# A change to a kernel

A Trainium2 kernel in raw Bass. Each change is traced through the code before it is run; then its result is given, and at the end why.

## The inputs

From the reference program:

~~~python
kernel_name = 'mk_adj_ffn_d2_adj_r2_13e86f'
~~~

The reference program's inputs, by name, type and shape:

~~~text
x: float32 [128, 128, 128]
adj: int32 [128, 128]
L0_gnn_W: float32 [128, 128]
L0_gnn_a: float32 [256, 1]
L0_ffn_gamma: float32 [128]
L0_ffn_beta: float32 [128]
L0_ffn_Wr: float32 [128, 8]
L0_ffn_br: float32 [8]
L0_ffn_W1: float32 [8, 128, 256]
L0_ffn_b1: float32 [8, 256]
L0_ffn_W2: float32 [8, 256, 128]
L0_ffn_b2: float32 [8, 128]
L1_gnn_W: float32 [128, 128]
L1_gnn_a: float32 [256, 1]
L1_ffn_router_w: float32 [32, 128]
L1_ffn_router_b: float32 [32]
L1_ffn_W1: float32 [32, 128, 32]
L1_ffn_b1: float32 [32, 32]
L1_ffn_W2: float32 [32, 32, 128]
L1_ffn_b2: float32 [32, 128]
~~~

## The kernel

This version passes the check below. Parts that the changes do not touch are left out, as marked.

~~~python
from contextlib import ExitStack
import concourse.bass as bass
from concourse import mybir
F32 = mybir.dt.float32
BF16 = mybir.dt.bfloat16
I32 = mybir.dt.int32
U32 = mybir.dt.uint32
ALU = mybir.AluOpType
ACT = mybir.ActivationFunctionType
AX = mybir.AxisListType
P = 128
NGRAPH = 128
G = 4
T = G * P
NG = NGRAPH // G
NTOK = NGRAPH * P
E0, H0 = 8, 256
E1, H1 = 32, 32
EPS = 1e-5
SLOPE = (0.2, 0.01)
MASKED = -(2.0 ** 100)
REGION = NTOK + 2 * P
NB = (E0 * (E0 - 1) // 2, E1)
NTILE = (NTOK // P + NB[0] - 1, NTOK // P + NB[1])
QUADS = NTILE[1] // 4
SECOND = {i: i - 2 for i in range(3, QUADS + 2)}
SECOND[1] = 0
DUMMY = (NB[0] // 2 * REGION, NB[1] // 2 * REGION)
ROW = 132
WLO, WHI, RS, ID = 128, 129, 130, 131
RA = ROW
NOWHERE = 1 << 20
EW = H0 + 2
PW = 2 * EW
VW = H1 + 1 + P
XW = P + 1
TWOS = [(t, 2) for t in range(0, NTILE[0] - 1, 2)] + [(t, 1) for t in range(NTILE[0] // 2 * 2, NTILE[0])]
OF_TILE = [(j, t - a) for j, (a, k) in enumerate(TWOS) for t in range(a, a + k)]
NX, NS, ND = 7, 10, 4
APART = 6
def first_of_two(n):
    return 0 if n % NS < (n - APART) % NS else 1
BATCH = [[(2 * b, 2) for b in range(NG // 2)] for l in range(2)]
ORDER = [(l * NG + g, k) for l in range(2) for g, k in BATCH[l]]
OF_GROUP = {g + d: b for b, (g, k) in enumerate(ORDER) for d in range(k)}
LAST = {g + k - 1: b for b, (g, k) in enumerate(ORDER)}
def parts(b):
    g, k = ORDER[b]
    i = g % NG + k - 1 + 6
    if k < 4:
        return i, i, i, i + 1
    return (i, i + 1, i + 2, i + 3) if i < NG - 1 else (i, i + 1, i + 1, i + 2)
PART = [[{parts(b)[p]: b for b in range(len(ORDER)) if ORDER[b][0] // NG == l} for p in range(4)] for l in range(2)]
RB = 4 * G
LOGITS = (T - G * E0, T - G * E1)
def program(nc, x, adj, W_0, a_0, gamma, beta, Wr, br, W1_0, b1_0, W2_0, b2_0,
            W_1, a_1, rw, rb, W1_1, b1_1, W2_1, b2_1, out):
    with ExitStack() as ctx:
        def sb(name, shape, dt=F32):
            return ctx.enter_context(nc.sbuf_tensor(name, shape, dt))
        sems = {}
        def sem(name):
            if name not in sems:
                sems[name] = ctx.enter_context(nc.semaphore(name))
            return sems[name]
        def after(eng, name, n, per=1, k=None):
            if n >= 0:
                eng.wait_ge(sem(name), per * n + (per if k is None else k))
        bank = [ctx.enter_context(nc.psum_tensor(f"bank{i}", [P, T], F32)) for i in range(8)]
        TP, XP, HB, SM = bank[0], bank[1], bank[4], bank[7]
        SB, AB = bank[2:4], bank[5:7]
        xs0 = nc.dram_tensor("xs0", [DUMMY[0] + P, ROW], F32, kind="Internal").ap()
        xs1 = nc.dram_tensor("xs1", [DUMMY[1] + P, ROW], F32, kind="Internal").ap()
        xs = (xs0, xs1)
        x2d = nc.dram_tensor("x2d", [NTOK, XW], F32, kind="Internal").ap()
        wpd = nc.dram_tensor("wpd", [NB[0] * P, PW], F32, kind="Internal").ap()
# ... lines 77 to 117 left out
        regf = sb("regf", [P, E1 // 2])
        first = [sb(f"first{l}", [P, NB[l] // 2, 2]) for l in range(2)]
        sgn = sb("sgn", [P, E1 // 2, 2])
        shift = sb("shift", [P, E1 // 2, 2])
        pad = sb("pad", [P, ROW])
# ... lines 123 to 144 left out
        qq = sb("qq", [P, G, P])
        staged = sb("staged", [P, NS, G, ROW + 1])
        stag = [staged[:, s, :, :] for s in range(NS)]
        lgb = sb("lgb", [P, 2 * G * E1])
# ... lines 149 to 158 left out
        ka = sb("ka", [P, RB])
        oh = sb("oh", [P, RB * NB[0]], BF16)
        base = [sb(f"base{s}", [P, E1]) for s in range(2)]
        pos = sb("pos", [P, RB * NB[0]])
        posoh = sb("posoh", [P, RB * NB[0]])
        dst = [sb(f"dst{s}", [P, RB], U32) for s in range(ND)]
        cnt = sb("cnt", [P, E1])
        cnti = sb("cnti", [P, E1], I32)
        ntsh = sb("ntsh", [P, E1], I32)
        cum = [sb(f"cum{s}", [P, 2 * E1]) for s in range(2)]
        ge = sb("ge", [P, 2, E1])
        gc = sb("gc", [P, 2, E1])
        bk = sb("bk", [P, 2])
        start = sb("start", [P, 2])
        off = sb("off", [P, 2])
        ohb = sb("ohb", [P, 2, E1])
        rb_ = sb("rb_", [P, E1])
        rbs = sb("rbs", [P, 2])
        sgs = sb("sgs", [P, 2])
        ta = sb("ta", [P, 2])
        tb = sb("tb", [P, 2])
        tc = sb("tc", [P, 2])
        td = sb("td", [P, 2])
        fillf = sb("fillf", [P, E1])
        filli = [sb(f"filli{l}", [P, E1], I32) for l in range(2)]
        tabf = [sb(f"tabf{l}", [P, 4, 2]) for l in range(2)]
        tab = [sb(f"tab{l}", [8, P], I32) for l in range(2)]
        hqT = [sb(f"hqT{s}", [H1 + 1, T]) for s in range(2)]
        with ExitStack() as early:
            def raw(name, shape, dt=F32):
                return early.enter_context(nc.sbuf_tensor(name, shape, dt))
            adj_i = raw("adj_i", [P, P], I32)
            adj_f = raw("adj_f", [P, P])
            arow = raw("arow", [P, 2, 2, P])
# ... lines 193 to 197 left out
        NXI, NW, NO = 20, 6, 14
        with ExitStack() as first_mixture:
            def fm(name, shape):
                return first_mixture.enter_context(nc.sbuf_tensor(name, shape, F32))
            xi = [fm(f"xi{s}", [P, ROW]) for s in range(NXI)]
            wt = [fm(f"wt{s}", [P, PW]) for s in range(NW)]
            xn = [fm(f"xn{s}", [P, P]) for s in range(2)]
# ... lines 205 to 212 left out
        TX = [bank[0][:, 0:P], bank[1][:, 0:P]]
        HID = [bank[2][:, :].rearrange("p (j s) -> p j s", j=4), bank[3][:, :].rearrange("p (j s) -> p j s", j=4)]
        YB = [bank[4][:, 0:2 * P], bank[5][:, 0:2 * P]]
        NXQ, NOQ, NVQ = 12, 8, 5
        xq = [sb(f"xq{s}", [P, G, ROW]) for s in range(NXQ)]
        xnq = sb("xnq", [P, G, P])
        xnqT = sb("xnqT", [P, T])
        vq = [sb(f"vq{s}", [P, G, H1 + 1]) for s in range(NVQ)]
        oq = [sb(f"oq{s}", [P, G, P]) for s in range(NOQ)]
        TQ, HQ, YQ = bank[0], bank[1:3], bank[3:5]
        def numbers(engine, ap, top):
            return nc.values_load_multi_w_load_instructions(
                ap, engines=[engine], min_val=0, max_val=top,
                skip_runtime_bounds_check_because="the table is made from counts of rows")[1]
        def column(engine, l, k, t, top):
            n = min(8, NTILE[l] - t)
            return numbers(engine, tab[l][2 * k + t // P:2 * k + t // P + 1, t % P:t % P + n], top)
        def rows_out(t):
            j = OF_TILE[t][0]
            return sem(f"x2_out{j % 8}"), 16 * sum(TWOS[a][1] for a in range(j % 8, j + 1, 8))
        vflat = vt[:, :, :].rearrange("p e c -> p (e c)")
        def g4(t):
            return t[:, :].rearrange("p (g f) -> p g f", g=G)
        block = ctx.enter_context(nc.Block())
        @block.sync
        def _(sp):
            def const(name, dst_, src):
                sp.dma_start(dst_, src).then_inc(sem(name), 16)
            def load(n):
                l, g = divmod(n, NG)
                after(sp, "x1", n - NX)
                sp.dma_start(xb[n % NX][:, :, 0:(P, XW)[l]], xg[l][g]).then_inc(sem(f"x_in{n % NX}"), 16)
            def fills(l, half):
                sp.wait_ge(sem("fill_row"), l + 1)
                for r in numbers(mybir.EngineType.SP, filli[l][0:1, 16 * half:min(16 * half + 16, NB[l])], DUMMY[l] - P):
                    sp.dma_start(xs[l][bass.ds(r, P), :], pad[:, :]).then_inc(sem(f"filled{l}"), 16)
            def scattered(l):
                for s in range(NS):
                    uses = sum(1 for n in range((l + 1) * NG) if n % NS == s)
                    sp.wait_ge(sem(f"scattered{s}"), 16 * G * uses)
                sp.wait_ge(sem(f"filled{l}"), 16 * (NB[l] + 1))
            load(0)
            const("graph_in", wraw[0][:, 0:P], W_0)
            const("graph_in", wraw[1][:, 0:P], W_1)
            for l, a in enumerate((a_0, a_1)):
                const("graph_in", arow[:, l, :, :], a.rearrange("(o k f) u -> o k (f u)", o=1, k=2).broadcast_to([P, 2, P]))
            const("adj_in", adj_i[:, :], adj)
            load(1)
            const("route_in", gcol[:, :], gamma.rearrange("(p u) -> p u", u=1))
            const("route_in", bcol[:, :], beta.rearrange("(p u) -> p u", u=1))
            const("route_in", wr_sb[:, :], Wr)
            const("route_in", brrow[:, :], br.rearrange("(u e) -> u e", u=1).broadcast_to([P, E0]))
            const("route_in", rw_row[:, :], rw)
            const("route_in", cl[1][:, :], rb.rearrange("(u e) -> u e", u=1).broadcast_to([P, E1]))
            const("w1_in", w1raw[:, :].rearrange("p (e h) -> p e h", e=E0), W1_0.rearrange("e d h -> d e h"))
            const("w1_in", b1row[:, :], b1_0.rearrange("e (c p) -> (e c) p", c=2))
            for n in range(2, NX):
                load(n)
            for c in range(2):
                const("w2_in", w2s[:, c * E0 * P:(c + 1) * E0 * P].rearrange("p (e d) -> p e d", e=E0),
                      W2_0[:, c * P:(c + 1) * P, :].rearrange("e p d -> p e d"))
            const("b2_in", b2raw[:, :], b2_0.rearrange("(u e) d -> u (e d)", u=1).broadcast_to([P, E0 * P]))
            const("v_in", v1raw[:, :].rearrange("p (e h) -> p e h", e=E1), W1_1.rearrange("e d h -> d e h"))
            sp.wait_ge(sem("vt_zero"), 1)
            const("v2_in", vt[0:H1, :, H1 + 1:VW], W2_1.rearrange("e h d -> h e d"))
            const("v2_in", vt[H1:H1 + 1, :, H1 + 1:VW], b2_1.rearrange("(u e) d -> u e d", u=1))
            sp.dma_start(vt[0:H1, :, H1], b1_1.rearrange("e h -> h e"), allow_slow_non_contiguous=True).then_inc(sem("v2_in"), 16)
            sp.wait_ge(sem("pad"), 2)
            for l in range(2):
                sp.dma_start(xs[l][DUMMY[l]:DUMMY[l] + P, :], pad[:, :]).then_inc(sem(f"filled{l}"), 16)
            pairs = [(a, b) for a in range(E0) for b in range(a + 1, E0)]
            for n in range(NX, NG):
                load(n)
                if n == NX + 1:
                    sp.wait_ge(sem("w1c"), 1)
                    sp.wait_ge(sem("spare"), 4)
                for k in range(max(2 * (n - NX - 1), 0), min(2 * (n - NX - 1) + 2, len(pairs))):
                    for h in range(2):
                        sp.dma_start(wpd[k * P:(k + 1) * P, h * EW:(h + 1) * EW],
                                     w1c[:, pairs[k][h], :]).then_inc(sem("wpd"), 16)
            fills(0, 0)
            scattered(0)
            sp.wait_ge(sem("wpd"), 16 * 2 * len(pairs))
            sp.wait_ge(sem("table"), 1)
            for t in range(NTILE[0]):
                if t >= NXI:
                    sp.wait_ge(*rows_out(t - NXI))
                if t % 8 == 0:
                    row = column(mybir.EngineType.SP, 0, 0, t, DUMMY[0])
                    wrow = column(mybir.EngineType.SP, 0, 1, t, (NB[0] - 1) * P)
                sp.dma_start(xi[t % NXI][:, :], xs0[bass.ds(row[t % 8], P), :]).then_inc(sem(f"tile_in{t % NXI}"), 16)
                after(sp, "gelu", t - NW)
                sp.dma_start(wt[t % NW][:, :], wpd[bass.ds(wrow[t % 8], P), :]).then_inc(sem(f"wt_in{t % NW}"), 16)
            for t in range(NTILE[0] - 15, NTILE[0], 2):
                sp.wait_ge(*rows_out(t))
            for n in range(NG, 2 * NG):
                load(n)
            fills(1, 0)
            scattered(1)
            sp.wait_ge(sem("table"), 2)
            for t in range(NTILE[1]):
                j, q = divmod(t, 4)
                if q == 0 and j >= NXQ:
                    sp.wait_ge(sem(f"stored{(j - NXQ) % NOQ}"), 16 * G * ((j - NXQ) // NOQ + 1))
                if t % 8 == 0:
                    row = column(mybir.EngineType.SP, 1, 0, t, DUMMY[1])
                sp.dma_start(xq[j % NXQ][:, q, :], xs1[bass.ds(row[t % 8], P), :]).then_inc(sem(f"tile_in{j % NXQ}"), 16)
            for s in range(NOQ):
                uses = sum(1 for j in range(QUADS) if j % NOQ == s)
                sp.wait_ge(sem(f"stored{s}"), 16 * G * uses)
        @block.gpsimd
        def _(pool):
# ... lines 325 to 374 left out
            pool.iota(tcoli[:, :], pattern=[[P, 2]], base=0, channel_multiplier=1)
            pool.iota(regi[:, :], pattern=[[REGION, E1 // 2]], base=0, channel_multiplier=0).then_inc(sem("iotas"), 1)
            pool.memset(onesb[:, :], 1.0).then_inc(sem("onesb"), 1)
            pool.memset(pad[:, :], 0.0).then_inc(sem("pad"), 1)
            pool.wait_ge(sem("onesb"), 1)
            pool.affine_select(out=below[:, :], in_=onesb[:, :], compare_op=ALU.is_gt, fill=0.0, base=0,
                               pattern=[[1, P]], channel_multiplier=-1)
            pool.wait_ge(sem("pad"), 1)
            pool.memset(pad[:, ID:ID + 1].bitcast(I32), NOWHERE).then_inc(sem("pad"), 1)
            pool.memset(vt[:, :, :], 0.0).then_inc(sem("vt_zero"), 1)
            def scatter(n, half):
                l, g = divmod(n, NG)
                s, b = n % NS, OF_GROUP[n]
                after(pool, "dst", b)
                after(pool, "ids", n)
                for q in (2 * half, 2 * half + 1):
                    c = (n - ORDER[b][0]) * G + q
                    pool.indirect_dma_start(out=xs[l], out_offset=bass.IndirectOffsetOnAxis(ap=dst[b % ND][:, c:c + 1], axis=0),
                                            in_=stag[s][:, q, 0:ROW], in_offset=None).then_inc(sem(f"scattered{s}"), 16)
            def graph_layer(l):
                leave = {}
                step = 0
                for g, k in BATCH[l]:
                    for d in range(k):
                        step = max(step + 1, parts(OF_GROUP[l * NG + g])[3])
                        leave[step] = g + d
                for i in range(max(leave) + 1):
                    if (0, 5)[l] <= i < NG + 5:
                        spreads(l, i)
                    if l == 0 and i == 3:
                        pool.wait_ge(sem("b2_in"), 16)
                        pool.tensor_scalar(b2s[:, :], b2raw[:, :], -1.0, None, ALU.add).then_inc(sem("b2_less"), 1)
                    if i in leave:
                        scatter(l * NG + leave[i], 0)
                        scatter(l * NG + leave[i], 1)
            graph_layer(0)
            def rows_leave(j, half):
                a, k = TWOS[j]
                after(pool, "x2_rstd", j)
                for t in range(a + half, min(a + half + 1, a + k)):
                    pool.indirect_dma_start(out=x2d, out_offset=bass.IndirectOffsetOnAxis(ap=xi[t % NXI][:, ID:ID + 1].bitcast(U32), axis=0),
                                            in_=ob[:, t % NO, :], in_offset=None, bounds_check=NTOK - 1,
                                            oob_is_err=False).then_inc(sem(f"x2_out{j % 8}"), 16)
            for j in range(len(TWOS) + 1):
# ... lines 419 to 430 left out
            graph_layer(1)
            for j in range(QUADS):
                after(pool, "oq", j)
                for q in range(4):
                    pool.indirect_dma_start(out=orow, out_offset=bass.IndirectOffsetOnAxis(
                        ap=xq[j % NXQ][:, q, ID:ID + 1].bitcast(U32), axis=0),
                        in_=oq[j % NOQ][:, q, :], in_offset=None, bounds_check=NTOK - 1,
                        oob_is_err=False).then_inc(sem(f"stored{j % NOQ}"), 16)
        @block.vector
        def _(dve):
            links = [0]
            def link(op):
                op.then_inc(sem("link"), 1)
                links[0] += 1
                dve.wait_ge(sem("link"), links[0])
            def settled():
                dve.wait_ge(sem("link"), links[0])
            def mark(op):
                op.then_inc(sem("link"), 1)
                links[0] += 1
                return op
            def stats(half, src):
                for q in range(G):
                    last = dve.bn_stats(st[:, half * G + q, :], src[:, q, 0:P])
                mark(last)
            def stats1(m):
                for q in range(G):
                    last = dve.bn_stats(st[:, q, :], stag[m % NS][:, q, 0:P])
                link(last)
                after(dve, "var_eps", m + APART - 1)
                for q in range(G):
                    last = dve.bn_aggr(mv[:, q, :], st[:, q, :])
                last.then_inc(sem("moments"), 1)
# ... lines 464 to 467 left out
                def one():
                    settled()
                    mark(dve.tensor_tensor(dm[:, own], st[:, own, 1], st[:, own, 4], ALU.subtract))
                    mark(dve.tensor_tensor(sm[:, own], st[:, own, 2], st[:, own, 5], ALU.add))
                def two():
                    settled()
                    mark(dve.scalar_tensor_tensor(qm[:, own], dm[:, own], 0.25, dm[:, own], ALU.mult, ALU.mult))
                def three():
                    settled()
                    after(dve, "var_eps", i)
                    dve.scalar_tensor_tensor(var[:, own], sm[:, own], 1.0 / P, qm[:, own], ALU.mult, ALU.add).then_inc(sem("moments"), 1)
# ... lines 479 to 496 left out
            for l in range(2):
                o = l * (P + 2)
                dve.tensor_copy(wcat[l][:, :], SM[:, o:o + P])
                dve.tensor_copy(wa1[l][:, :], SM[:, o + P:o + P + 1].broadcast_to([P, P]))
                last = dve.tensor_copy(wa2[l][:, :], SM[:, o + P + 1:o + P + 2].broadcast_to([P, P]))
            last.then_inc(sem("wcat"), 1)
            def routing_weights(part):
                if part == 0:
                    dve.wait_ge(sem("route_in"), 16 * 6)
                    link(dve.tensor_scalar(gk[:, :], gcol[:, :], (1.0 + EPS) ** -0.5, None, ALU.mult))
                    dve.tensor_scalar(wrg[:, :], wr_sb[:, :], gk[:, 0:1], None, ALU.mult).then_inc(sem("gk"), 1)
                elif part == 1:
                    dve.wait_ge(sem("rwT_ps"), 1)
# ... lines 510 to 515 left out
            def tables(part):
                if part == 1:
                    return numbers_ready()
                for s in range(2):
                    dve.memset(hqT[s][H1:H1 + 1, :], 1.0)
            def numbers_ready():
                dve.wait_ge(sem("iotas"), 1)
                dve.tensor_copy(rev[:, :], revi[:, :])
                dve.tensor_copy(iota[:, :], iotai[:, :])
                dve.tensor_copy(tcol[:, :], tcoli[:, :])
                link(dve.tensor_copy(regf[:, :], regi[:, :]))
                for l in range(2):
                    dve.tensor_copy(first[l][:, :, 0], regf[:, 0:NB[l] // 2])
                    dve.tensor_scalar(first[l][:, :, 1], regf[:, 0:NB[l] // 2], -1.0, -(REGION - 1.0), ALU.mult, ALU.add)
                dve.memset(sgn[:, :, 0], 1.0)
                dve.memset(sgn[:, :, 1], -1.0)
                dve.memset(shift[:, :, 0], 0.0)
                link(dve.memset(shift[:, :, 1], -(P - 1.0)))
            def expert_weights(part):
# ... lines 535 to 539 left out
                elif part == 3:
                    dve.wait_ge(sem("w1_in"), 16 * 2)
                    dve.tensor_scalar(w1g[:, :], w1raw[:, :], gk[:, 0:1], None, ALU.mult).then_inc(sem("w1g"), 1)
                elif part == 1:
                    dve.wait_ge(sem("b1_ps"), 1)
# ... lines 545 to 561 left out
            def residual(n):
                l = n // NG
                after(dve, "er", n)
                if n >= NS:
                    dve.wait_ge(sem(f"scattered{n % NS}"), 16 * G * (n // NS))
                to = stag[n % NS][:, :, 0:P]
                if l == 0:
                    link(dve.scalar_tensor_tensor(qq[:, :, :], ee[:, :, :], 1.0, xb[n % NX][:, :, 0:P], ALU.min, ALU.add))
                    dve.tensor_tensor(to, qq[:, :, :], rl[:, :, :], ALU.add).then_inc(sem("x1"), 1)
                else:
                    dve.tensor_tensor(to, xb[n % NX][:, :, 0:P], rl[:, :, :], ALU.add).then_inc(sem("x1"), 1)
            def scores(n):
                l = n // NG
                after(dve, "s_ps", n)
                after(dve, "exps", n - 1)
                link(dve.reduce_max(nmax[:, :], g4(SB[n % 2]), AX.X, negate=True))
                dve.scalar_tensor_tensor(nm[:, :], nmax[:, :], SLOPE[l], nmax[:, :], ALU.mult, ALU.min).then_inc(sem("nm"), 1)
            def ge3(t, k, E):
                return t[:, 0:k * G * E].rearrange("p (g e) -> p g e", e=E)
            def logits(n):
                E = (E0, E1)[n // NG]
                g, k = ORDER[OF_GROUP[n]]
                after(dve, "lg_ps", n)
                after(dve, "rstd", n + APART)
                o = (n - g) * G
                dve.tensor_tensor(ge3(lgb, k, E)[:, o:o + G, :], SM[:, LOGITS[n // NG]:LOGITS[n // NG] + G * E].rearrange("p (g e) -> p g e", g=G),
                                  stag[n % NS][:, :, RS:RS + 1].broadcast_to([P, G, E]), ALU.mult).then_inc(sem("lg"), 1)
            def wide(c, k, E):
                return c[:, 0:k * G].unsqueeze(2).broadcast_to([P, k * G, E])
            def rows(t, k, E):
                return t[:, 0:E].unsqueeze(1).broadcast_to([P, k * G, E])
            def best(src, k, E, r, m, key):
                a, c = ge3(la, k, E), ge3(lk, k, E)
                link(dve.reduce_max(m[:, 0:k * G], src, AX.X))
                link(dve.tensor_tensor(a, src, wide(m, k, E), ALU.is_ge))
                link(dve.tensor_tensor(c, a, rows(r, k, E), ALU.mult))
                link(dve.reduce_max(key[:, 0:k * G], c, AX.X))
            def first0(b, k):
                E = E0
                L = ge3(lg, k, E)
                link(dve.tensor_tensor(L, ge3(lgb, k, E), rows(cl[0], k, E), ALU.add))
                best(L, k, E, powers, ma, k1)
            def second0(b, k):
                E = E0
                L = ge3(lg, k, E)
                link(dve.tensor_tensor(ge3(la, k, E), rows(powers, k, E), wide(k1, k, E), ALU.is_equal))
                link(dve.scalar_tensor_tensor(L, ge3(la, k, E), -1e38, L, ALU.mult, ALU.add))
                best(L, k, E, powers, mb, k2)
            def pair0(b, k):
                w = k * G
                mark(dve.tensor_tensor(ka[:, 0:w], k1[:, 0:w], k2[:, 0:w], ALU.add))
                dve.tensor_tensor(sd[:, 0:w], k1[:, 0:w], k2[:, 0:w], ALU.is_gt)
                after(dve, "th", b - 1)
                mark(dve.tensor_tensor(hd[:, 0:w], ma[:, 0:w], mb[:, 0:w], ALU.subtract))
                settled()
                dve.scalar_tensor_tensor(hd[:, 0:w], sd[:, 0:w], 0.5, hd[:, 0:w], ALU.subtract, ALU.mult).then_inc(sem("hd"), 1)
                after(dve, "rank_ps", b - 1)
                dve.tensor_tensor(ge3(oh, k, NB[0]), rows(codes, k, NB[0]), wide(ka, k, NB[0]), ALU.is_equal).then_inc(sem("oh"), 1)
            def route1(b, k):
                E = E1
                link(dve.tensor_tensor(ge3(lg, k, E), ge3(lgb, k, E), rows(cl[1], k, E), ALU.add))
                best(ge3(lg, k, E), k, E, rev, ma, k1)
                after(dve, "rank_ps", b - 1)
                dve.tensor_tensor(ge3(oh, k, E), rows(rev, k, E), wide(k1, k, E), ALU.is_equal).then_inc(sem("oh"), 1)
            def places(b):
                g, k = ORDER[b]
                l, w = g // NG, k * G
                B = NB[l]
# ... lines 630 to 635 left out
                if l == 0:
                    after(dve, "th", b)
                    h = 0
                    while h < k:
                        s = (g + h) % NS
                        run = min(k - h, NS - s)
                        t = th[:, h * G:(h + run) * G].rearrange("p (r g) -> p r g", g=G)
                        dve.tensor_scalar(staged[:, s:s + run, :, WLO], t, 0.5, 0.5, ALU.mult, ALU.add)
# ... lines 644 to 647 left out
                if b >= ND:
                    for m in range(ORDER[b - ND][0], sum(ORDER[b - ND])):
                        dve.wait_ge(sem(f"scattered{m % NS}"), 16 * G * (m // NS + 1))
                with nc.allow_low_precision(reason="row numbers are whole and below 2**24"):
                    dve.reduce_sum(dst[b % ND][:, 0:w], ge3(posoh, k, B), AX.X,
                                   apply_absolute_value=True).then_inc(sem("dst"), 1)
                after(dve, "base", b)
            def tile_table(l):
                B = NB[l]
                end = base[len(BATCH[0]) % 2 if l == 0 else len(ORDER) % 2][:, 0:B]
                f = first[l][:, :, :].rearrange("p a b -> p (a b)")
                s = sgn[:, :, :].rearrange("p a b -> p (a b)")[:, 0:B]
                sh = shift[:, :, :].rearrange("p a b -> p (a b)")[:, 0:B]
                link(dve.tensor_tensor(fillf[:, 0:B], end, s, ALU.mult))
                dve.tensor_tensor(filli[l][:, 0:B], fillf[:, 0:B], sh, ALU.add).then_inc(sem("fill_row"), 1)
                link(dve.tensor_tensor(cnt[:, 0:B], end, f, ALU.subtract))
                link(dve.tensor_scalar(cnti[:, 0:B], cnt[:, 0:B], P - 1.0, None, ALU.add))
                for c in range(2):
                    dve.memset(cum[c][:, 0:E1], 0.0)
                link(dve.tensor_scalar(ntsh[:, 0:B], cnti[:, 0:B], 7, None, ALU.logical_shift_right))
                link(dve.tensor_copy(cum[0][:, E1:E1 + B], ntsh[:, 0:B]))
                for k in range(5):
                    a, d = cum[k % 2], cum[(k + 1) % 2]
                    link(dve.tensor_tensor(d[:, E1:E1 + B], a[:, E1:E1 + B], a[:, E1 - 2 ** k:E1 - 2 ** k + B], ALU.add))
                c = cum[1][:, E1:E1 + B].unsqueeze(1).broadcast_to([P, 2, B])
                link(dve.tensor_tensor(ge[:, :, 0:B], tcol[:, :].unsqueeze(2).broadcast_to([P, 2, B]), c, ALU.is_ge))
                link(dve.tensor_tensor(gc[:, :, 0:B], ge[:, :, 0:B], c, ALU.mult))
                dve.reduce_sum(bk[:, :], ge[:, :, 0:B], AX.X)
                link(dve.reduce_max(start[:, :], gc[:, :, 0:B], AX.X))
                link(dve.tensor_tensor(rb_[:, 0:B], f, s, ALU.mult))
                link(dve.tensor_tensor(rb_[:, 0:B], rb_[:, 0:B], sh, ALU.add))
                dve.tensor_tensor(off[:, :], tcol[:, :], start[:, :], ALU.subtract)
                link(dve.tensor_tensor(ohb[:, :, 0:B], iota[:, 0:B].unsqueeze(1).broadcast_to([P, 2, B]),
                                       bk[:, :].unsqueeze(2).broadcast_to([P, 2, B]), ALU.is_equal))
                dve.tensor_tensor(ge[:, :, 0:B], ohb[:, :, 0:B], rb_[:, 0:B].unsqueeze(1).broadcast_to([P, 2, B]), ALU.mult)
                link(dve.tensor_tensor(gc[:, :, 0:B], ohb[:, :, 0:B], s.unsqueeze(1).broadcast_to([P, 2, B]), ALU.mult))
                dve.reduce_sum(rbs[:, :], ge[:, :, 0:B], AX.X)
                link(dve.reduce_sum(sgs[:, :], gc[:, :, 0:B], AX.X))
                link(dve.tensor_tensor(ta[:, :], off[:, :], sgs[:, :], ALU.mult))
                link(dve.scalar_tensor_tensor(tb[:, :], ta[:, :], float(P), rbs[:, :], ALU.mult, ALU.add))
                link(dve.tensor_scalar(ta[:, :], bk[:, :], float(B), float(DUMMY[l]), ALU.is_equal, ALU.mult))
                dve.tensor_tensor(tabf[l][:, 0, :], ta[:, :], tb[:, :], ALU.add)
                link(dve.tensor_scalar(bk[:, :], bk[:, :], B - 1.0, None, ALU.min))
                last = dve.tensor_scalar(tabf[l][:, 1, :], bk[:, :], float((P, VW)[l]), None, ALU.mult)
                if l == 0:
                    link(dve.tensor_scalar(ta[:, :], bk[:, :], 7.0, None, ALU.is_ge))
                    for thr in (13.0, 18.0, 22.0, 25.0, 27.0):
                        link(dve.scalar_tensor_tensor(ta[:, :], bk[:, :], thr, ta[:, :], ALU.is_ge, ALU.add))
                    dve.tensor_scalar(tabf[0][:, 2, :], ta[:, :], float(P), None, ALU.mult)
                    link(dve.tensor_scalar(tb[:, :], ta[:, :], -0.5, 7.5, ALU.mult, ALU.add))
                    link(dve.tensor_tensor(tb[:, :], tb[:, :], ta[:, :], ALU.mult))
                    link(dve.tensor_tensor(tc[:, :], bk[:, :], tb[:, :], ALU.subtract))
                    link(dve.scalar_tensor_tensor(td[:, :], tc[:, :], 1.0, ta[:, :], ALU.add, ALU.add))
                    last = dve.tensor_scalar(tabf[0][:, 3, :], td[:, :], float(P), None, ALU.mult)
                last.then_inc(sem("tabf"), 1)
                n = 8 if l == 0 else 4
                dve.wait_ge(sem("tab_ps"), l + 1)
                dve.tensor_copy(tab[l][0:n, :], SM[0:n, 0:P]).then_inc(sem("table"), 1)
            def graph_layer(l):
                at = 0 if l == 0 else len(BATCH[0])
                for i in range(NG + 8):
                    n = l * NG + i
                    moments = ()
                    if l == 0 and i < NG + 5:
                        if i + 1 < NG:
                            dve.wait_ge(sem(f"x_in{(n + 1) % NX}"), 16 * ((n + 1) // NX + 1))
                            stats(first_of_two(n + 1), xb[(n + 1) % NX])
                        moments = spread_parts(i)
                        moments[0]()
                    if l == 0 and i == 0:
                        for part in moments[1:]:
                            part()
                        routing_weights(0)
                        expert_weights(0)
                        tables(0)
                    if i == 1:
                        scores(n - 1)
                        if l == 0:
                            for part in moments[1:]:
                                part()
                            expert_weights(3)
                            tables(1)
                    if l == 0 and 2 <= i <= 3:
                        routing_weights(i - 1)
                        expert_weights(i - 1)
                    if i == 4:
                        dve.tensor_copy(base[at % 2][:, 0:NB[l]],
                                        first[l][:, :, :].rearrange("p a b -> p (a b)")).then_inc(sem("base0"), 1)
                        after(dve, "base0", l)
                    if 0 <= i - 2 < NG:
                        weights(n - 2, moments[1:])
                    elif i > 1:
                        for part in moments[1:]:
                            part()
                    if i in PART[l][3]:
                        places(PART[l][3][i])
                    if 0 <= i - 6 < NG:
                        logits(n - 6)
                        if n - 6 in LAST:
                            after(dve, "lg", n - 6)
                    if l == 0:
                        for p, part in enumerate((first0, second0, pair0)):
                            if i in PART[0][p]:
                                b = PART[0][p][i]
                                part(b, ORDER[b][1])
                    elif i in PART[1][0]:
                        b = PART[1][0][i]
                        route1(b, ORDER[b][1])
                    if 0 < i - 1 < NG:
                        scores(n - 1)
                    if 0 <= i - 4 < NG:
                        residual(n - 4)
                        after(dve, "x1", n - 4)
                        if l == 0:
                            stats(1 - first_of_two(n - 4 + APART), stag[(n - 4) % NS])
                        else:
                            stats1(n - 4)
                tile_table(l)
            graph_layer(0)
            def scaled(t):
                dve.wait_ge(sem(f"tile_in{t % NXI}"), 16 * (t // NXI + 1))
                after(dve, "xn_ps", t - 2)
                dve.tensor_scalar(xn[t % 2][:, :], xi[t % NXI][:, 0:P], xi[t % NXI][:, RS:RS + 1], None,
                                  ALU.mult).then_inc(sem("xn"), 1)
            experts = [[], []]
            def biased(t, h):
                if t % 8 == 0:
                    experts[h] = column(mybir.EngineType.DVE, 0, 2 + h, t, (E0 - 1) * P)
                if h == 1:
                    after(dve, "biased", 2 * t)
                to, x = xr[t % 3][:, :], xi[t % NXI]
                dve.scalar_tensor_tensor(to, b2s[:, bass.ds(experts[h][t % 8], P)], x[:, (WLO, WHI)[h]:(WLO, WHI)[h] + 1],
                                         x[:, 0:P] if h == 0 else to, ALU.mult, ALU.add).then_inc(sem("biased"), 1)
# ... lines 781 to 820 left out
            for i in range(QUADS + 2):
                j = i
                if j < QUADS:
                    dve.wait_ge(sem(f"tile_in{j % NXQ}"), 16 * (len(range(j % NXQ, NTILE[0], NXI)) + 4 * (j // NXQ + 1)))
                    after(dve, "xq_ps", j - 1)
                    dve.tensor_tensor(xnq[:, :, :], xq[j % NXQ][:, :, 0:P],
                                      xq[j % NXQ][:, :, RS:RS + 1].broadcast_to([P, G, P]), ALU.mult).then_inc(sem("xnq"), 1)
                j = SECOND.get(i, -1)
                if j >= 0:
# ... lines 830 to 835 left out
        def _(act):
            act.wait_ge(sem("ident"), 1)
            act.activation(identb[:, :], ident[:, :], ACT.Copy).then_inc(sem("identb"), 1)
            def spare(k):
                after(act, "spare_ps", k)
                if k < 4:
                    act.activation(w1c[:, 2 * k:2 * k + 2, 0:H0], TP[:, :].rearrange("p (e h) -> p e h", e=2),
                                   ACT.Copy).then_inc(sem("spare"), 1)
                else:
                    act.wait_ge(sem("v2_in"), 16 * 3)
                    act.activation(vt[:, (k - 4) * 16:(k - 3) * 16, 0:H1], TP[:, :].rearrange("p (e h) -> p e h", e=16),
                                   ACT.Copy).then_inc(sem("spare"), 1)
            def graph_layer(l):
                for i in range(NG + 8):
                    n = l * NG + i
                    if 0 <= i - 1 < NG:
                        after(act, "tx_ps", n - 1)
                        after(act, "s_ps", n - 2)
                        act.activation(xT[:, :], TP[:, :], ACT.Copy).then_inc(sem("xT"), 1)
                    if l == 0 and i - 1 in PART[0][2]:
                        b = PART[0][2][i - 1]
                        after(act, "hd", b)
                        act.activation(th[:, 0:ORDER[b][1] * G], hd[:, 0:ORDER[b][1] * G], ACT.Tanh).then_inc(sem("th"), 1)
                    if 0 <= i - 2 < NG:
                        m = n - 2
                        after(act, "nm", m)
                        after(act, "pm", m - 1)
                        S = g4(SB[m % 2])
                        for q in range(G):
                            act.activation(p1[:, q, :], S[:, q, :], ACT.Exp, bias=nm[:, q:q + 1])
                            last = act.activation(p2[:, q, :], S[:, q, :], ACT.Exp, bias=nm[:, q:q + 1], scale=SLOPE[l])
                        last.then_inc(sem("exps"), 1)
                    if l == 0 and 2 <= i < 8:
                        spare(i - 2)
                    if 0 <= i - 4 < NG:
                        m = n - 4
                        after(act, "att_ps", m)
                        after(act, "rinv", m)
                        after(act, "x1", m - 1)
                        for q in range(G):
                            z = AB[m % 2][:, q * P:(q + 1) * P]
                            if l == 0:
                                act.activation(ee[:, q, :], z, ACT.Exp, scale=rinv[m % 3][:, q:q + 1])
                            last = act.activation(rl[:, q, :], z, ACT.Relu, scale=rinv[m % 3][:, q:q + 1])
                        last.then_inc(sem("er"), 1)
                    if 0 <= i - 5 < NG:
                        after(act, "x1_ps", n - 5)
                        after(act, "lg_ps", n - 6)
                        act.activation(x1T[:, :], XP[:, :], ACT.Copy).then_inc(sem("x1T"), 1)
                    if i < NG:
                        act.wait_ge(sem(f"x_in{n % NX}"), 16 * (n // NX + 1))
                        if l == 0:
                            after(act, "rstd", n)
                        after(act, "tx_ps", n - 1)
                        for q in range(G):
                            inverse = stag[n % NS][:, q, RA:RA + 1] if l == 0 else xb[n % NX][:, q, P:XW]
                            last = act.activation(xs_[:, q, :], xb[n % NX][:, q, 0:P], ACT.Copy, scale=inverse)
                        last.then_inc(sem("xn_g"), 1)
                    if 0 <= i - 1 < NG:
                        m = n - 1
                        after(act, "h_ps", m)
                        after(act, "att_ps", m - 3)
                        act.activation(hg[m % 3][:, :], HB[:, :], ACT.Copy).then_inc(sem("hg"), 1)
                    if 0 <= i - 2 < NG:
                        after(act, "pt_ps", n - 2)
                        after(act, "att_ps", n - 3)
                        act.activation(pt[:, :], XP[:, :], ACT.Copy).then_inc(sem("pt"), 1)
            def fills(l):
                act.wait_ge(sem("fill_row"), l + 1)
                for r in numbers(mybir.EngineType.Activation, filli[l][0:1, 16:NB[l]], DUMMY[l] - P):
                    act.dma_start(xs[l][bass.ds(r, P), :], pad[:, :]).then_inc(sem(f"filled{l}"), 16)
            graph_layer(0)
            fills(0)
            for t in range(NTILE[0]):
                after(act, "l1", t)
                after(act, "l2", t - 2)
                for j in range(4):
                    c = (j // 2) * EW + H0 + j % 2
                    last = act.activation(hT[t % 2][:, j, :], HID[t % 2][:, j, :], ACT.Gelu, bias=wt[t % NW][:, c:c + 1])
                last.then_inc(sem("gelu"), 1)
            graph_layer(1)
            fills(1)
            act.wait_ge(sem("table"), 2)
            act.wait_ge(sem("v2_in"), 16 * 3)
            def copies(j):
                if j % 2 == 0:
                    expert[:] = column(mybir.EngineType.Activation, 1, 1, 4 * j, (E1 - 1) * VW)
                after(act, "hq_ps", j - NVQ)
                after(act, "hqT", j - NVQ)
                for q in range(4):
                    last = act.activation(vq[j % NVQ][:, q, :], vflat[:, bass.ds(expert[4 * (j % 2) + q], H1 + 1)], ACT.Copy)
                last.then_inc(sem("vq"), 1)
            def inner(j):
                after(act, "hq_ps", j)
                after(act, "yq", j - 2)
                for q in range(4):
                    c = slice(q * P, (q + 1) * P)
                    last = act.activation(hqT[j % 2][0:H1, c], HQ[j % 2][0:H1, c], ACT.Relu, bias=vq[j % NVQ][0:H1, q, H1:H1 + 1])
                last.then_inc(sem("hqT"), 1)
            expert = []
            copies(0)
            copies(1)
            for i in range(QUADS + 1):
                if 2 <= i + 1 < QUADS:
                    copies(i + 1)
                if i < QUADS:
                    after(act, "xq_ps", i)
                    after(act, "hq_ps", i - 1)
# ... lines 944 to 949 left out
        def _(pe):
# ... lines 951 to 956 left out
            def routing_weights(part):
                if part == 0:
                    pe.wait_ge(sem("route_in"), 16 * 6)
                    pe.transpose(SM[:, 0:E1], rw_row[:, :], ident[0:E1, 0:E1]).then_inc(sem("rwT_ps"), 1)
                    return
                pe.wait_ge(sem("gk"), 1)
                pe.wait_ge(sem("rwT"), 1)
                pe.matmul(SM[:, 0:E0], cmat[:, :], wrg[:, :], start=True, stop=False, skip_group_check=True)
                pe.matmul(SM[:, E0:E0 + E1], cmat[:, :], rwT[:, :], start=False, stop=False, skip_group_check=True)
                pe.matmul(SM[:, E0 + E1:E0 + E1 + E0], bcol[:, 0:1].broadcast_to([P, P]), wr_sb[:, :], start=False, stop=True,
                          skip_group_check=True).then_inc(sem("wrc_ps"), 1)
            def first_bias(part):
                if part == 0:
                    pe.wait_ge(sem("w1_in"), 16 * 2)
                    pe.wait_ge(sem("bdiag"), 1)
                    for k in range(E0 * 2):
                        last = pe.matmul(AB[1][0:E0 * 2, 0:P], bdiag[:, k, :], w1raw[:, k * P:(k + 1) * P], start=(k == 0),
                                         stop=(k == E0 * 2 - 1))
                    last.then_inc(sem("b1_ps"), 1)
                else:
                    pe.wait_ge(sem("b1t"), 1)
                    pe.transpose(AB[1][:, P:P + E0 * 2], b1t[:, :], ident[0:E0 * 2, 0:E0 * 2]).then_inc(sem("b1_ps"), 1)
            def spare(k):
                if k < 4:
                    pe.wait_ge(sem("w1g"), 1)
                    pe.matmul(TP[:, :], cmat[:, :], w1g[:, k * T:(k + 1) * T], start=True, stop=True).then_inc(sem("spare_ps"), 1)
                else:
                    pe.wait_ge(sem("v_in"), 16)
                    pe.matmul(TP[:, :], cmat[:, :], v1raw[:, (k - 4) * T:(k - 3) * T], start=True,
                              stop=True).then_inc(sem("spare_ps"), 1)
            def turn(to, src, done):
                for q in range(G):
                    last = pe.transpose(to[:, q * P:(q + 1) * P], src[:, q, 0:P], ident[:, :])
                last.then_inc(sem(done), 1)
            def graph_layer(l):
                E = (E0, E1)[l]
                B = NB[l]
                for i in range(NG + 8):
                    n = l * NG + i
                    if 0 <= i - 1 < NG:
# ... lines 997 to 1010 left out
                        S = SB[m % 2]
# ... lines 1012 to 1136 left out
_INS = ["x", "adj", "L0_gnn_W", "L0_gnn_a", "L0_ffn_gamma", "L0_ffn_beta", "L0_ffn_Wr", "L0_ffn_br", "L0_ffn_W1",
        "L0_ffn_b1", "L0_ffn_W2", "L0_ffn_b2", "L1_gnn_W", "L1_gnn_a", "L1_ffn_router_w", "L1_ffn_router_b",
        "L1_ffn_W1", "L1_ffn_b1", "L1_ffn_W2", "L1_ffn_b2"]
def kernel(**inputs):
# ... lines 1141 to 1145 left out
    for name in _INS:
        a = np.ascontiguousarray(inputs[name])
        arrays[f"in_{name}"] = a
        args.append(nc.dram_tensor(f"in_{name}", a.shape, mybir.dt.from_np(a.dtype), kind="ExternalInput").ap())
    o = nc.dram_tensor("out", [NGRAPH, P, P], F32, kind="ExternalOutput").ap()
# ... lines 1151 to 1154 left out
~~~

## The check

Each version is built for the chip and then run in the instruction-level simulator with its race detector on. The run must end, and the outputs must be finite and agree with the reference within bounds. A version can fail by a data race, a semaphore race, a deadlock, NaN or inf, wrong values, a read of memory that it has not written, or a refusal by the build. The simulator fills memory that was never written with NaN and refuses most reads of bytes that still belong to an earlier tile. The race detector takes semaphore waits and drains, with what follows from them, as order. Queue order serves between TensorE's matmuls and transposes, except in the row-tile case below; on another engine it does not order a compute instruction's write after an earlier compute instruction's read, whatever the distance. It also counts as data races, when nothing orders them, two engines on one PSUM bank and 32-partition quadrant, reads included; two matmuls from different row tiles of one tiling mode into one bank and quadrant; and two Pool instructions in which different Q7 cores both read or both write the same 16 partitions, the cores being counted from each operand's start partition. A wait on an engine's compute instruction covers its earlier compute instructions. Most reads of SBUF or PSUM bytes last written under another tensor's name are refused, padding included.

## Change 1, to the kernel above

~~~diff
--- before.py
+++ after.py
@@ -19,7 +19,7 @@
 EPS = 1e-5
 SLOPE = (0.2, 0.01)
 MASKED = -(2.0 ** 100)
-REGION = NTOK + 2 * P
+REGION = NTOK + P
 NB = (E0 * (E0 - 1) // 2, E1)
 NTILE = (NTOK // P + NB[0] - 1, NTOK // P + NB[1])
 QUADS = NTILE[1] // 4
@@ -168,6 +168,7 @@
         cum = [sb(f"cum{s}", [P, 2 * E1]) for s in range(2)]
         ge = sb("ge", [P, 2, E1])
         gc = sb("gc", [P, 2, E1])
+        gl = sb("gl", [P, 2, E1])
         bk = sb("bk", [P, 2])
         start = sb("start", [P, 2])
         off = sb("off", [P, 2])
@@ -179,8 +180,6 @@
         tb = sb("tb", [P, 2])
         tc = sb("tc", [P, 2])
         td = sb("td", [P, 2])
-        fillf = sb("fillf", [P, E1])
-        filli = [sb(f"filli{l}", [P, E1], I32) for l in range(2)]
         tabf = [sb(f"tabf{l}", [P, 4, 2]) for l in range(2)]
         tab = [sb(f"tab{l}", [8, P], I32) for l in range(2)]
         hqT = [sb(f"hqT{s}", [H1 + 1, T]) for s in range(2)]
@@ -242,15 +241,11 @@
                 l, g = divmod(n, NG)
                 after(sp, "x1", n - NX)
                 sp.dma_start(xb[n % NX][:, :, 0:(P, XW)[l]], xg[l][g]).then_inc(sem(f"x_in{n % NX}"), 16)
-            def fills(l, half):
-                sp.wait_ge(sem("fill_row"), l + 1)
-                for r in numbers(mybir.EngineType.SP, filli[l][0:1, 16 * half:min(16 * half + 16, NB[l])], DUMMY[l] - P):
-                    sp.dma_start(xs[l][bass.ds(r, P), :], pad[:, :]).then_inc(sem(f"filled{l}"), 16)
             def scattered(l):
                 for s in range(NS):
                     uses = sum(1 for n in range((l + 1) * NG) if n % NS == s)
                     sp.wait_ge(sem(f"scattered{s}"), 16 * G * uses)
-                sp.wait_ge(sem(f"filled{l}"), 16 * (NB[l] + 1))
+                sp.wait_ge(sem(f"filled{l}"), 16)
             load(0)
             const("graph_in", wraw[0][:, 0:P], W_0)
             const("graph_in", wraw[1][:, 0:P], W_1)
@@ -279,7 +274,9 @@
             sp.dma_start(vt[0:H1, :, H1], b1_1.rearrange("e h -> h e"), allow_slow_non_contiguous=True).then_inc(sem("v2_in"), 16)
             sp.wait_ge(sem("pad"), 2)
             for l in range(2):
-                sp.dma_start(xs[l][DUMMY[l]:DUMMY[l] + P, :], pad[:, :]).then_inc(sem(f"filled{l}"), 16)
+                between = xs[l][0:P, :]
+                between = bass.AP(tensor=between.tensor, offset=between.offset, ap=[[ROW, P], [REGION * ROW, NB[l] // 2 + 1], [1, ROW]])
+                sp.dma_start(between, pad[:, :].unsqueeze(1).broadcast_to([P, NB[l] // 2 + 1, ROW])).then_inc(sem(f"filled{l}"), 16)
             pairs = [(a, b) for a in range(E0) for b in range(a + 1, E0)]
             for n in range(NX, NG):
                 load(n)
@@ -290,7 +287,6 @@
                     for h in range(2):
                         sp.dma_start(wpd[k * P:(k + 1) * P, h * EW:(h + 1) * EW],
                                      w1c[:, pairs[k][h], :]).then_inc(sem("wpd"), 16)
-            fills(0, 0)
             scattered(0)
             sp.wait_ge(sem("wpd"), 16 * 2 * len(pairs))
             sp.wait_ge(sem("table"), 1)
@@ -307,7 +303,6 @@
                 sp.wait_ge(*rows_out(t))
             for n in range(NG, 2 * NG):
                 load(n)
-            fills(1, 0)
             scattered(1)
             sp.wait_ge(sem("table"), 2)
             for t in range(NTILE[1]):
@@ -525,7 +520,7 @@
                 dve.tensor_copy(tcol[:, :], tcoli[:, :])
                 link(dve.tensor_copy(regf[:, :], regi[:, :]))
                 for l in range(2):
-                    dve.tensor_copy(first[l][:, :, 0], regf[:, 0:NB[l] // 2])
+                    dve.tensor_scalar(first[l][:, :, 0], regf[:, 0:NB[l] // 2], float(P), None, ALU.add)
                     dve.tensor_scalar(first[l][:, :, 1], regf[:, 0:NB[l] // 2], -1.0, -(REGION - 1.0), ALU.mult, ALU.add)
                 dve.memset(sgn[:, :, 0], 1.0)
                 dve.memset(sgn[:, :, 1], -1.0)
@@ -658,8 +653,6 @@
                 f = first[l][:, :, :].rearrange("p a b -> p (a b)")
                 s = sgn[:, :, :].rearrange("p a b -> p (a b)")[:, 0:B]
                 sh = shift[:, :, :].rearrange("p a b -> p (a b)")[:, 0:B]
-                link(dve.tensor_tensor(fillf[:, 0:B], end, s, ALU.mult))
-                dve.tensor_tensor(filli[l][:, 0:B], fillf[:, 0:B], sh, ALU.add).then_inc(sem("fill_row"), 1)
                 link(dve.tensor_tensor(cnt[:, 0:B], end, f, ALU.subtract))
                 link(dve.tensor_scalar(cnti[:, 0:B], cnt[:, 0:B], P - 1.0, None, ALU.add))
                 for c in range(2):
@@ -681,10 +674,14 @@
                                        bk[:, :].unsqueeze(2).broadcast_to([P, 2, B]), ALU.is_equal))
                 dve.tensor_tensor(ge[:, :, 0:B], ohb[:, :, 0:B], rb_[:, 0:B].unsqueeze(1).broadcast_to([P, 2, B]), ALU.mult)
                 link(dve.tensor_tensor(gc[:, :, 0:B], ohb[:, :, 0:B], s.unsqueeze(1).broadcast_to([P, 2, B]), ALU.mult))
+                dve.tensor_tensor(gl[:, :, 0:B], ohb[:, :, 0:B], cnt[:, 0:B].unsqueeze(1).broadcast_to([P, 2, B]), ALU.mult)
                 dve.reduce_sum(rbs[:, :], ge[:, :, 0:B], AX.X)
                 link(dve.reduce_sum(sgs[:, :], gc[:, :, 0:B], AX.X))
-                link(dve.tensor_tensor(ta[:, :], off[:, :], sgs[:, :], ALU.mult))
-                link(dve.scalar_tensor_tensor(tb[:, :], ta[:, :], float(P), rbs[:, :], ALU.mult, ALU.add))
+                link(dve.reduce_sum(tc[:, :], gl[:, :, 0:B], AX.X))
+                link(dve.tensor_scalar(tc[:, :], tc[:, :], -float(P), None, ALU.add))
+                link(dve.scalar_tensor_tensor(ta[:, :], off[:, :], float(P), tc[:, :], ALU.mult, ALU.min))
+                link(dve.tensor_tensor(ta[:, :], ta[:, :], sgs[:, :], ALU.mult))
+                link(dve.tensor_tensor(tb[:, :], ta[:, :], rbs[:, :], ALU.add))
                 link(dve.tensor_scalar(ta[:, :], bk[:, :], float(B), float(DUMMY[l]), ALU.is_equal, ALU.mult))
                 dve.tensor_tensor(tabf[l][:, 0, :], ta[:, :], tb[:, :], ALU.add)
                 link(dve.tensor_scalar(bk[:, :], bk[:, :], B - 1.0, None, ALU.min))
@@ -900,12 +897,7 @@
                         after(act, "pt_ps", n - 2)
                         after(act, "att_ps", n - 3)
                         act.activation(pt[:, :], XP[:, :], ACT.Copy).then_inc(sem("pt"), 1)
-            def fills(l):
-                act.wait_ge(sem("fill_row"), l + 1)
-                for r in numbers(mybir.EngineType.Activation, filli[l][0:1, 16:NB[l]], DUMMY[l] - P):
-                    act.dma_start(xs[l][bass.ds(r, P), :], pad[:, :]).then_inc(sem(f"filled{l}"), 16)
             graph_layer(0)
-            fills(0)
             for t in range(NTILE[0]):
                 after(act, "l1", t)
                 after(act, "l2", t - 2)
@@ -914,7 +906,6 @@
                     last = act.activation(hT[t % 2][:, j, :], HID[t % 2][:, j, :], ACT.Gelu, bias=wt[t % NW][:, c:c + 1])
                 last.then_inc(sem("gelu"), 1)
             graph_layer(1)
-            fills(1)
             act.wait_ge(sem("table"), 2)
             act.wait_ge(sem("v2_in"), 16 * 3)
             def copies(j):
~~~

### Trace

1. Hunks in order.
 - `REGION` goes from NTOK+2P = 16640 to NTOK+P = 16512. `DUMMY` becomes 14·16512 = 231168 and 16·16512 = 264192, and `xs0`, `xs1` and the `regi` iota step follow.
 - `gl` [P,2,E1] is added. `fillf` and `filli` are dropped.
 - SP `fills` is dropped, and `scattered` waits `filled{l}` at 16 instead of 16·(NB+1).
 - The static pad DMA becomes one strided DMA per layer over NB/2+1 blocks.
 - The calls `fills(0,0)` and `fills(1,0)` go.
 - `first[l][:,:,0]` gains +128.
 - `tile_table` loses the two fill ops and the `fill_row` increment. It gains `gl`, a count in `tc` and a min.
 - ACT `fills` and both of its calls go.

2. SBUF: `gl` adds 256 B per partition, while `fillf` (128 B) and two `filli` (128 B each) leave. The total falls by 128 B.

3. Semaphores. Both waits on `fill_row` were in the removed `fills` functions, and its only printed increment is removed with them. `filled{l}` now gets one DMA of 16, and `sp.wait_ge(sem(f"filled{l}"), 16)` needs exactly the full count. The ACT `fills` stood between `graph_layer(0)` and the Gelu loop, whose first line is `after(act, "l1", t)`. After layer 1 there remains `act.wait_ge(sem("table"), 2)`. So no reader loses its own wait.

4. Does a region still hold its rows? Region a covers rows a·16512 to a·16512+16511. Rows 0..127 of it are pad. The upward bin starts at +128 and the downward bin at +16511, since `first[..,1]` = -(a·16512) - 16511 and `dst` takes the absolute value. Between them are 16384 = NTOK rows, and two bins together hold at most NTOK rows, so even one bin with every token fits and misses the pads. The lines of `places` that form `pos` are left out; the up and down convention is read from `sgn`, `shift` and `cnt = end - f`.

5. Pad DMA. The destination AP is [[132,128],[16512·132,n],[1,132]], with n = 15 and 17. Block a, partition p lands in row a·16512+p. The last block starts at `DUMMY[l]` and ends at DUMMY+127, the last row of the DRAM tensor. The source is `pad` unsqueezed and broadcast to [P,n,ROW]: dim 0 steps one partition, and the step-0 dim only repeats a source, which the Trainium skill's DMA page permits. No destination element is named twice. Each of 16 engines gets 8·17 descriptors of 528 B, far below 65,535. `sp.wait_ge(sem("pad"), 2)` covers both writes of `pad`, including the `NOWHERE` column.

6. Tile starts, up bin. rb_ = f·1+0 = a·16512+128. For c = 300 there are 3 tiles: off·128 = 0, 128, 256 against c-128 = 172, giving 0, 128, 172. Rows 172..299 are all written. For c = 5: min(0,-123) = -123, start a·16512+5, so 123 pad rows and then 5 real ones. For c = 128 the result is 0. With a = 0, c = 1 the start is 1, so no register is negative.

7. Down bin. With X = a·16512+16511, f = -X and rb_ = X-127. For c = 300 the third start is X-127-172 = X-299, covering X-299..X-172; the bin's lowest row is X-299. For c = 5 the start is X-127+123 = X-4, covering X-4..X and then 123 rows from (a+1)·16512, the next pad block. For the last pair that block is the dummy one, also written. All rows read are initialized.

8. Dummy tiles. bk = B matches no entry of `iota[:,0:B]`, so rbs = sgs = 0 and tc = 0-128. ta = -128·0 = 0, tb = 0, and the equality term gives DUMMY. `column(..., DUMMY[l])` admits it. A bin with c = 0 takes no tile.

9. DVE hazards in the new lines. `cnt` is written under a link and never rewritten before `gl` reads it; `ohb` is linked. The ge product is issued before `link(... gc ...)`, so it is covered for the `rbs` sum. `gl` is unmarked, but `link(dve.reduce_sum(sgs...))` follows it on DVE, and a wait on an instruction covers the earlier ones. So `reduce_sum(tc, gl)` is ordered, as is `rbs` for its later reader. The `tc` update, the `ta` min, the `ta` product and the `tb` sum are each linked. `off` was issued before `link(... ohb ...)`. The later `ta` overwrite follows the linked read by `tb`.

10. Reuse. In layer 0 `tc` is rewritten by the linked `dve.tensor_tensor(tc...)`, whose predecessors are waited. `gl` in layer 1 follows many links. The first tile_table op now reads `end` directly; `places` finishes with `after(dve, "base", b)`, and that wait still stands. `first` with +128 is ordered by the closing `link(dve.memset(shift...))` before the `base0` copy at i = 4. Its input `regf` is linked too.

11. Operand legality. `tensor_scalar` with an fp32 immediate, `scalar_tensor_tensor` with mult then min, and `tensor_tensor` with a broadcast input all act on fp32 SBUF tiles from partition 0. Values stay below 2^24: the largest is 264192. Sums into fp32 `tc` match the existing `rbs` form.

12. Do overlapping last tiles change results? For c = 300 rows 172..255 of the bin lie in tiles 2 and 3. Both use the same expert weights, since `tabf[..,1]` depends on bk alone. Each row is computed from its own data, so both copies carry equal values. Within one scatter the indices up to `NTOK - 1` remain distinct and the pad rows' `NOWHERE` is skipped by `bounds_check`, so the Trainium skill's warning about repeated indices in one DMA does not apply.

13. But are these two writes ordered? `rows_leave` issues scatters into `x2d` for consecutive tiles with no printed wait on `x2_out` between them, and the final loop does the same into `orow` with `stored`. The Trainium skill says two DMAs of one queue are not ordered, so this is a true unordered write-write on the same DRAM rows, new with this change. Bytes are identical, so either order leaves the right data; no accumulate is involved. Readers of x2d wait `rows_out` for the last tiles, so both have landed.

14. Would that be counted? In the passing code many scatters with destination AP `xs[l]` are in flight together beside the unordered static pad write, so the detector does not take the scatter's whole AP as its footprint. Either it resolves real rows, and then flags step 13, or it leaves data-dependent rows out. The printed lines do not decide between the two. The strided pad write is disjoint from scattered rows element by element.

15. Weighing. Arithmetic, initialization, counts and DVE order all close. The riskiest new access is the doubled row writes to `x2d` and `out`; values are closed by the shared bk and weights, but no line orders them. If anything fails, it should be a data race there. The forecast is a pass, with that reservation.

Verdict before the run: it passes the check (chance of passing: 69 in 100).

### Result

The version failed with a data race.

~~~text
RaceCondition: Single-core race (core 0)
WRITE(x2d) without proper synchronization with prior op WRITE(x2d) that updates x2_out2 to 16, but this WRITE only waited on x2_out2 >= 0. Both are SDMA packets (numbered per (queue, engine) ring, over the whole run, in the order their producers registered them): prior is packet #132 on SWDGE queue 0 (qPoolDynamic) engine 15; current is packet #133 on SWDGE queue 0 (qPoolDynamic) engine 0: different SDMA engines of one queue, and nothing but a waited semaphore orders packets across engines. Remedy: wait the earlier DMA's semaphore before issuing the later one, or keep every packet of one desti [cut]
Prior Instruction I-4834 :  PL DMACopy out=[dt.float32@x2d_set:[[129, 16384], [1, 129]]] in=[dt.float32@ob_set+516:[[1806, 128], [1, 129]], dt.uint32@xi4_set+131:[[132, 128], [1, 1]], R[Pool_val_16383_4832]] queue=qPoolDynamic mode=Copy oob_is_err=False cce_op=AluOpType.bypass single_packet=False ant_dge_precooked=False  update:S[x2_out2]+=16
Current Instruction I-4840 :  PL DMACopy out=[dt.float32@x2d_set:[[129, 16384], [1, 129]]] in=[dt.float32@ob_set+645:[[1806, 128], [1, 129]], dt.uint32@xi5_set+131:[[132, 128], [1, 1]], R[Pool_val_16383_4838]] queue=qPoolDynamic mode=Copy oob_is_err=False cce_op=AluOpType.bypass single_packet=False ant_dge_precooked=False  update:S[x2_out2]+=16
~~~

## Trying a fix

Step 13 found it: prior I-4834 scatters tile 4 (`xi4`) and raises `x2_out2` to 16; current I-4840 scatters tile 5 (`xi5`) having waited for 0. Only neighbouring tiles overlap, so each scatter must await its predecessor's count; `orow` needs likewise. The remedy is cut.

~~~diff
--- before.py
+++ after.py
@@ -408,4 +408,7 @@
                 after(pool, "x2_rstd", j)
                 for t in range(a + half, min(a + half + 1, a + k)):
+                    if t > 0:
+                        done, count = rows_out(t - 1)
+                        pool.wait_ge(done, count - 16 * half)
                     pool.indirect_dma_start(out=x2d, out_offset=bass.IndirectOffsetOnAxis(ap=xi[t % NXI][:, ID:ID + 1].bitcast(U32), axis=0),
                                             in_=ob[:, t % NO, :], in_offset=None, bounds_check=NTOK - 1,
@@ -428,4 +431,7 @@
                 after(pool, "oq", j)
                 for q in range(4):
+                    if j + q > 0:
+                        a, b = divmod(4 * j + q - 1, 4)
+                        pool.wait_ge(sem(f"stored{a % NOQ}"), 16 * (G * (a // NOQ) + b + 1))
                     pool.indirect_dma_start(out=orow, out_offset=bass.IndirectOffsetOnAxis(
                         ap=xq[j % NXQ][:, q, ID:ID + 1].bitcast(U32), axis=0),
~~~

Every scatter after the first now waits for its predecessor's full completion. For tile 5 that is 16 on `x2_out2`, for tile 6 it is 32; `stored` counts likewise follow issue order. Each awaited DMA was issued earlier by Pool, so no cycle arises if the left-out loop keeps the halves in order, as the message suggests. A last tile overlaps only the one before it. A second fault in layer 1 remains possible but unlikely. Chance of passing: 87 in 100.

The patched version passed the check.

The run confirms that the added waits clear the reported race, and nothing further showed; the patched version was not run on a chip. It cures the fault but adds more order than needed: disjoint neighbours wait too, so scatters into `x2d`, and those into `orow`, no longer overlap. The change stays whole. The `orow` waits were not tested alone. That the left-out loop keeps the halves in order was a guess, which the forecast says.

## Why change 1 failed

The deciding rule is the check's own: order between two DMA writes of the same bytes comes from semaphore waits and drains, with what follows from them. The message adds that nothing but a waited semaphore orders packets across engines. Before the change, distinct rows protected these unwaited scatters: tiles were disjoint, and padded rows carried `NOWHERE`, above `NTOK - 1`.

On a chip, both plain copies should carry the same row values from the same data and expert, and readers wait for both. So likely only the checker objects (not run).

The trace in hindsight. Step 13 found the kind of write pair: "a true unordered write-write on the same DRAM rows, new with this change". Step 14 then went wrong. It held that the detector may leave "data-dependent rows out" and that "the printed lines do not decide", and step 15 forecast a pass on that doubt.

The check names a data race as a failure and grants no exception for DRAM, for indirect rows or for equal bytes. The passing kernel's unwaited scatters showed only that disjoint rows are tolerated. They gave no ground for thinking real overlaps are ignored. Equal values in step 12 answered the question of wrong results, not the question of order.

The trace's second place, the doubled rows of `orow`, rests on the same clamp. The first run's message names only `x2d`, and the patched version orders both places while the clamp stays. Steps 2, 5, 6 and 7 recount correctly.

To carry over. When a change lets consecutive tiles overlap in rows that indirect DMAs later scatter, check that a semaphore wait separates those scatters; equal bytes keep the values right but do not order the writes, and this race detector compares the real rows.
